# A change to a kernel

A Trainium2 kernel in raw Bass. Each change is traced through the code before it is run; then its result is given, and at the end why.

## The inputs

From the reference program:

~~~python
kernel_name = 'mk_conv_seq_d2_conv_nhwc512_r4_1cea1b'
~~~

The reference program's inputs, by name, type and shape:

~~~text
x: float32 [4, 16, 16, 128]
L0_conv_wf: float32 [128, 16]
L0_conv_bf: float32 [16]
L0_conv_wg: float32 [128, 16]
L0_conv_bg: float32 [16]
L0_conv_wh: float32 [128, 64]
L0_conv_bh: float32 [64]
L0_conv_wo: float32 [64, 128]
L0_conv_bo: float32 [128]
L0_conv_gamma: float32 [1]
L0_conv_wc: float32 [256, 128]
L0_conv_bc: float32 [128]
L0_conv_bn_scale: float32 [128]
L0_conv_bn_bias: float32 [128]
L0_conv_bn_mean: float32 [128]
L0_conv_bn_var: float32 [128]
L1_conv_w_q: float32 [128, 128]
L1_conv_b_q: float32 [128]
L1_conv_w_k: float32 [128, 128]
L1_conv_b_k: float32 [128]
L1_conv_w_v: float32 [128, 128]
L1_conv_b_v: float32 [128]
L1_conv_w_o: float32 [128, 128]
L1_conv_b_o: float32 [128]
~~~

## The kernel

This version passes the check below.

~~~python
from contextlib import ExitStack
import numpy as np
import concourse.bass as bass
from concourse import mybir
ALU = mybir.AluOpType
ACT = mybir.ActivationFunctionType
F32 = mybir.dt.float32
AX = mybir.AxisListType
P = 128
B, H, W, C = 4, 16, 16, 128
N = H * W
T = N // P
D0 = C // 8
DH = C // 2
HEADS, D = 8, 16
HALF, J = 2, 4
G = C // D
I, E = 4, 2
PIX = N // HEADS
PH, PW = H // 2, W // 2
POOLED = PH * PW
PP = POOLED // HEADS
M = G * PP
Q = 32
VW = D + 1
EPS = 1e-3
WARM = 5
TEMP = float(np.sqrt(D))
FIRST = {"wfg": 48, "bf": 1, "bg": 1, "var": 1, "x0": N}
PREP = {"wo_t": DH, "wc1": C, "wc2": C, "wh_t": C, "gamma": 1, "bc": 1, "bo": 1, "bh": 1, "bn_scale": 1,
        "bn_bias": 1, "bn_mean": 1, "ident": P}
KV = 2 * E * D + D
LATE = {"wkv": G * KV, "wq": C, "wo1": C, "bq": I, "bk": M, "bv": D, "inv_count": POOLED, "bo1": 1}
def columns(fields):
    at, out = 0, {}
    for name, width in fields.items():
        out[name] = slice(at, at + width)
        at += width
    return out, at
def build(nc, first_d, x_d, prep_d, late_d, out_t):
    with ExitStack() as ctx:
        def sb(name, *shape):
            return ctx.enter_context(nc.sbuf_tensor(name, [P, *shape], F32))
        def bank(name):
            return ctx.enter_context(nc.psum_tensor(name, [P, 512], F32))
        def sem(name):
            return ctx.enter_context(nc.semaphore(name))
        at_f, n_f = columns(FIRST)
        at_p, n_p = columns(PREP)
        at_l, n_l = columns(LATE)
        first, prep, late = sb("first", n_f), sb("prep", n_p), sb("late", n_l)
        def f_(name, rows=slice(0, P)):
            return first[rows, at_f[name]]
        def p_(name, rows=slice(0, P)):
            return prep[rows, at_p[name]]
        def l_(name, rows=slice(0, P)):
            return late[rows, at_l[name]]
        ident = p_("ident")
        x_rest = sb("x_rest", B - 1, N)
        f = sb("f", B, N)
        g = sb("g", B, N)
        wow = sb("wow", C)
        w3 = sb("w3", C)
        wsum = sb("wsum", C)
        var_eps, neg_half, rstd, bn_scale, bn_const, bn_mid, bn_bias = (
            sb(n, 1) for n in ("var_eps", "neg_half", "rstd", "bn_scale", "bn_const", "bn_mid", "bn_bias"))
        val0 = sb("val0", B, T, C)
        nmax0, sum0, rsum0 = sb("nmax0", B, T), sb("sum0", B, T), sb("rsum0", B, T)
        p0 = sb("p0", B, T, N)
        p0n = sb("p0n", B, T, N)
        pt0 = sb("pt0", B, T, T, P)
        y = sb("y", B, H + 1, W)
        xp_sum = sb("xp_sum", B, PH, PW)
        xp = sb("xp", B, POOLED)
        q_raw = sb("q_raw", B, N)
        q_heads = sb("q_heads", B, HALF, I, PIX)
        k_rows = sb("k_rows", B, HALF, J, M)
        k_heads = sb("k_heads", B, HALF, E, J, M)
        v_t = sb("v_t", B, HEADS, M)
        v_heads = sb("v_heads", B, HEADS // 2, 2, VW)
        max1 = sb("max1", B, HALF, E * J)
        d1 = sb("d1", B, HALF, E * J, M)
        p1 = sb("p1", B, HALF, E * J * M)
        pt1 = sb("pt1", B, HALF, 4, P)
        rsum1 = sb("rsum1", B, HALF * E * J)
        o_rows = sb("o_rows", B, HALF, J, E, D)
        o_cols = sb("o_cols", B, N)
        res = sb("res", B, N)
        warm, warm_exp = sb("warm", P), sb("warm_exp", 1)
        bk_fg, bk_y, bk_o, bk_k = bank("bk_fg"), bank("bk_y"), bank("bk_o"), bank("bk_k")
        bk_s0 = [bank("bk_s0a"), bank("bk_s0b")]
        bk_s1 = [bank("bk_s1a"), bank("bk_s1b")]
        wow_at, w3_at, c_at = slice(0, C), slice(C, 2 * C), slice(2 * C, 2 * C + 1)
        v0_ps = bk_y[:, 0:T * C]
        v1_ps = bk_y[:, 448:512]
        o_ps = bk_o[:, 0:HALF * E * J * VW]
        V0 = 2 * E * D
        first_in, x_in, prep_in, late_in = sem("first_in"), sem("x_in"), sem("prep_in"), sem("late_in")
        warm_clear, fg_clear, y_clear, k_clear, v_clear, v_ones = (
            sem("warm_clear"), sem("fg_clear"), sem("y_clear"), sem("k_clear"), sem("v_clear"), sem("v_ones"))
        wsum_made, wow_ps, wow_kept, w3_ps, w3_kept, c_kept = (
            sem("wsum_made"), sem("wow_ps"), sem("wow_kept"), sem("w3_ps"), sem("w3_kept"), sem("c_kept"))
        rstd_inputs, rstd_ready, bn_ready, dve_step = sem("rstd_inputs"), sem("rstd_ready"), sem("bn_ready"), sem("dve_step")
        fg_ps, f_kept, g_dve, g_act = sem("fg_ps"), sem("f_kept"), sem("g_dve"), sem("g_act")
        v0_done, v0_kept = sem("v0_done"), sem("v0_kept")
        s0_ps, max0_ready, exp0_done = sem("s0_ps"), sem("max0_ready"), sem("exp0_done")
        rsum0_ready, p0_dve, p0_pool = sem("rsum0_ready"), sem("p0_dve"), sem("p0_pool")
        pt0_ps, pt0_kept, y_ps, y_kept = sem("pt0_ps"), sem("pt0_kept"), sem("y_ps"), sem("y_kept")
        pooled, q_ps, q_turned, q_kept = sem("pooled"), sem("q_ps"), sem("q_turned"), sem("q_kept")
        kv_ps, k_biased, k_dve, k_act, vt_kept, v_ps_done, v_kept = (
            sem("kv_ps"), sem("k_biased"), sem("k_dve"), sem("k_act"), sem("vt_kept"), sem("v_ps_done"),
            sem("v_kept"))
        s1_ps, sub1_done, exp1_done, pt1_ps, pt1_kept, o_ps_done = (
            sem("s1_ps"), sem("sub1_done"), sem("exp1_done"), sem("pt1_ps"), sem("pt1_kept"), sem("o_ps_done"))
        o_kept, o_turned, res_ps, res_kept, stored = (sem("o_kept"), sem("o_turned"), sem("res_ps"),
                                                      sem("res_kept"), sem("stored"))
        def image(b):
            return f_("x0") if b == 0 else x_rest[:, b - 1, :]
        BLOCKS = [(e, j) for e in range(E) for j in range(J)]
        ACT_BLOCKS = 4
        DVE_IMAGES = 1
        def spread_block(b, e, j):
            return (k_heads[j * Q:(j + 1) * Q, b, :, e, j, :], k_rows[e * Q:(e + 1) * Q, b, :, j, :])
        block = ctx.enter_context(nc.Block())
        @block.sync
        def _(sp):
            sp.dma_start(first[:], first_d).then_inc(first_in, 16)
            sp.dma_start(prep[:], prep_d).then_inc(prep_in, 16)
            sp.dma_start(x_rest[:].rearrange("c b n -> c (b n)"), x_d).then_inc(x_in, 16)
            sp.dma_start(late[:], late_d).then_inc(late_in, 16)
            for b in range(B):
                sp.wait_ge(res_kept, b + 1)
                sp.dma_start(out_t[:, b * N:(b + 1) * N], res[:, b, :]).then_inc(stored, 16)
            sp.wait_ge(stored, 16 * B)
        @block.gpsimd
        def _(pool):
            nc.gpsimd.memset(f[:], 0.0).then_inc(fg_clear, 1)
            nc.gpsimd.memset(g[:], 0.0).then_inc(fg_clear, 1)
            nc.gpsimd.memset(neg_half[:], -0.5).then_inc(rstd_inputs, 1)
            pool.wait_ge(first_in, 16)
            nc.gpsimd.tensor_scalar(var_eps[:], f_("var"), EPS, None, ALU.add).then_inc(rstd_inputs, 1)
            pool.wait_ge(rstd_inputs, 2)
            nc.gpsimd.tensor_tensor(rstd[:], var_eps[:], neg_half[:], ALU.pow).then_inc(rstd_ready, 1)
            pool.wait_ge(prep_in, 16)
            nc.gpsimd.tensor_tensor(wsum[:], p_("wc1"), p_("wc2"), ALU.add).then_inc(wsum_made, 1)
            nc.gpsimd.memset(y[:, :, H, :], 0.0).then_inc(y_clear, 1)
            nc.gpsimd.memset(k_heads[:], 0.0).then_inc(k_clear, 1)
            nc.gpsimd.memset(v_heads[:], 0.0).then_inc(v_clear, 1)
            pool.wait_ge(v_clear, 1)
            for s in range(2):
                nc.gpsimd.memset(v_heads[64 * s:64 * s + 64, :, :, s, D:VW], 1.0).then_inc(v_ones, 1)
            pool.wait_ge(v_ones, 2)
            def norm_0(b, t):
                pool.wait_ge(rsum0_ready, T * (b - DVE_IMAGES) + t + 1)
                nc.gpsimd.tensor_tensor(p0n[:, b, t, :], p0[:, b, t, :], rsum0[:, b, t:t + 1].to_broadcast([P, N]),
                                        ALU.mult).then_inc(p0_pool, 1)
            def bias_q(b):
                if b == 0:
                    pool.wait_ge(late_in, 16)
                pool.wait_ge(q_turned, b + 1)
                nc.gpsimd.tensor_tensor(q_heads[:, b], q_raw[:, b, :].rearrange("c (s i p) -> c s i p", s=HALF, i=I),
                                        l_("bq").unsqueeze(1).unsqueeze(3).to_broadcast([P, HALF, I, PIX]),
                                        ALU.add).then_inc(q_kept, 1)
            for b in range(B):
                if b + 1 < B:
                    norm_0(b + 1, 0)
                    norm_0(b + 1, 1)
                bias_q(b)
        @block.tensor
        def _(pe):
            mm, turn = nc.tensor.matmul, nc.tensor.transpose
            def project_fg(b):
                pe.wait_ge(x_in if b else first_in, 16)
                if b >= 1:
                    pe.wait_ge(f_kept, b)
                    wait_g(b)
                if b >= 2:
                    pe.wait_ge(q_turned, b - 1)
                if b >= 3:
                    pe.wait_ge(res_kept, b - 2)
                mm(bk_fg[0:48, 0:N], f_("wfg"), image(b), start=True, stop=True).then_inc(fg_ps, 1)
            def wait_g(images):
                pe.wait_ge(g_dve, min(images, DVE_IMAGES))
                if images > DVE_IMAGES:
                    pe.wait_ge(g_act, images - DVE_IMAGES)
            def weights_1():
                pe.wait_ge(prep_in, 16)
                mm(bk_y[0:DH, wow_at], p_("wo_t"), p_("wc1"), start=True, stop=True).then_inc(wow_ps, 1)
            def weights_2():
                pe.wait_ge(wow_kept, 1)
                mm(bk_y[:, w3_at], p_("wh_t", slice(0, DH)), wow[0:DH, :], start=True, stop=True)
                mm(bk_y[:, c_at], p_("wc1"), p_("bo"), start=True, stop=False)
                mm(bk_y[:, c_at], wow[0:DH, :], p_("bh", slice(0, DH)), start=False, stop=True).then_inc(w3_ps, 1)
            def values_0(b):
                if b == 0:
                    pe.wait_ge(w3_kept, 1)
                    pe.wait_ge(c_kept, 1)
                else:
                    pe.wait_ge(y_kept, b)
                for t in range(T):
                    last = mm(v0_ps[:, t * C:(t + 1) * C], image(b)[:, t * P:(t + 1) * P], w3[:], start=True, stop=True)
                last.then_inc(v0_done, 1)
            def scores_0(b, t):
                if t == 0:
                    if b == 0:
                        pe.wait_ge(fg_clear, 2)
                    pe.wait_ge(f_kept, b + 1)
                    wait_g(b + 1)
                if b >= 1:
                    pe.wait_ge(pt0_kept, T * (b - 1) + t + 1)
                mm(bk_s0[t][:, 0:N], g[:, b, t * P:(t + 1) * P], f[:, b, :], start=True, stop=True).then_inc(s0_ps, 1)
            def turn_0(b, t):
                if b == 0:
                    pe.wait_ge(prep_in, 16)
                if b < DVE_IMAGES:
                    pe.wait_ge(p0_dve, T * b + t + 1)
                else:
                    pe.wait_ge(p0_pool, T * (b - DVE_IMAGES) + t + 1)
                for m in range(T):
                    last = turn(bk_s0[t][:, m * P:(m + 1) * P], p0n[:, b, t, m * P:(m + 1) * P], ident)
                last.then_inc(pt0_ps, 1)
            def conv_0(b):
                if b == 0:
                    pe.wait_ge(wsum_made, 1)
                else:
                    pe.wait_ge(v_kept, 2 * b)
                pe.wait_ge(v0_kept, b + 1)
                mm(bk_y[:, 0:N], wsum[:], image(b), start=True, stop=False)
                pe.wait_ge(pt0_kept, T * (b + 1))
                for m in range(T):
                    last = mm(bk_y[:, 0:N].rearrange("c (t n) -> c t n", t=T), val0[:, b, m, :], pt0[:, b, :, m, :],
                              start=False, stop=(m == T - 1))
                last.then_inc(y_ps, 1)
            def queries(b):
                if b == 0:
                    pe.wait_ge(late_in, 16)
                pe.wait_ge(f_kept, min(b + 2, B))
                wait_g(min(b + 2, B))
                if b >= 2:
                    pe.wait_ge(res_kept, b - 1)
                pe.wait_ge(y_kept, b + 1)
                for s in range(HALF):
                    pixels = y[:, b, s * H // 2:(s + 1) * H // 2, :].rearrange("c h w -> c (h w)")
                    last = mm(bk_fg[:, s * P:(s + 1) * P], pixels, l_("wq"), start=True, stop=True)
                last.then_inc(q_ps, 1)
            def keys_values(b):
                pe.wait_ge(pooled, b + 1)
                if b >= 1:
                    pe.wait_ge(k_biased, b)
                    pe.wait_ge(vt_kept, b)
                out = bk_k[0:KV, :].rearrange("c (h g p) -> c h g p", h=HEADS, g=G)
                for gk in range(G):
                    last = mm(out[:, :, gk, :], l_("wkv")[:, gk * KV:(gk + 1) * KV], xp[:, b, :], start=True, stop=True)
                last.then_inc(kv_ps, 1)
            def turn_values(b):
                pe.wait_ge(vt_kept, b + 1)
                pe.wait_ge(v0_kept, min(b + 2, B))
                pe.wait_ge(y_kept, b + 1)
                for k in range(HEADS // 2):
                    last = turn(v1_ps[:, k * D:(k + 1) * D],
                                v_t[V0:V0 + D, b, 2 * k:2 * k + 2, :].rearrange("c h m -> c (h m)"),
                                ident[V0:V0 + D, V0:V0 + D])
                last.then_inc(v_ps_done, 1)
            def scores_1(b, s):
                pe.wait_ge(q_kept, b + 1)
                pe.wait_ge(k_dve, b + 1)
                pe.wait_ge(k_act, b + 1)
                if b >= 1:
                    pe.wait_ge(pt1_kept, HALF * (b - 1) + s + 1)
                mm(bk_s1[s][:, :], q_heads[:, b, s].rearrange("c i p -> c (i p)"),
                   k_heads[:, b, s].rearrange("c e j m -> c (e j m)"), start=True, stop=True).then_inc(s1_ps, 1)
            def turn_1(b, s):
                pe.wait_ge(exp1_done, HALF * b + s + 1)
                for k in range(4):
                    last = turn(bk_s1[s][:, k * P:(k + 1) * P], p1[:, b, s, k * P:(k + 1) * P], ident)
                last.then_inc(pt1_ps, 1)
            def attend_1(b, s):
                pe.wait_ge(v_kept, 2 * (b + 1))
                if b >= 1:
                    pe.wait_ge(o_kept, HALF * b)
                pe.wait_ge(pt1_kept, HALF * b + s + 1)
                for k in range(4):
                    at = (s * 4 + k) * 2 * VW
                    last = mm(o_ps[:, at:at + 2 * VW], pt1[:, b, s, k, :],
                              v_heads[:, b, s * 2 + k % 2].rearrange("m h v -> m (h v)"), start=True, stop=True)
                last.then_inc(o_ps_done, 1)
            def conv_1(b):
                pe.wait_ge(o_turned, b + 1)
                pe.wait_ge(q_turned, min(b + 2, B))
                mm(bk_fg[:, 0:N], l_("wo1"), o_cols[:, b, :], start=True, stop=True).then_inc(res_ps, 1)
            def warm_up():
                pe.wait_ge(warm_clear, 1)
                for _ in range(WARM):
                    mm(bk_k[:, 0:P], warm[:], warm[:], start=True, stop=True)
            warm_up()
            project_fg(0)
            weights_1()
            scores_0(0, 0)
            scores_0(0, 1)
            weights_2()
            values_0(0)
            turn_0(0, 0)
            turn_0(0, 1)
            project_fg(1)
            conv_0(0)
            scores_0(1, 0)
            scores_0(1, 1)
            values_0(1)
            keys_values(0)
            queries(0)
            for b in range(B):
                turn_values(b)
                if b >= 1:
                    conv_1(b - 1)
                if b + 1 < B:
                    turn_0(b + 1, 0)
                    turn_0(b + 1, 1)
                scores_1(b, 0)
                if b + 2 < B:
                    project_fg(b + 2)
                scores_1(b, 1)
                if b + 1 < B:
                    conv_0(b + 1)
                turn_1(b, 0)
                if b + 2 < B:
                    scores_0(b + 2, 0)
                    scores_0(b + 2, 1)
                    values_0(b + 2)
                turn_1(b, 1)
                if b + 1 < B:
                    keys_values(b + 1)
                    queries(b + 1)
                attend_1(b, 0)
                attend_1(b, 1)
            conv_1(B - 1)
        @block.scalar
        def _(act):
            sc = nc.scalar
            def keep_f(b):
                act.wait_ge(fg_ps, b + 1)
                if b == 0:
                    act.wait_ge(fg_clear, 2)
                sc.activation(f[0:D0, b, :], bk_fg[0:D0, 0:N], ACT.Identity, bias=f_("bf", slice(0, D0))).then_inc(f_kept, 1)
            def keep_g(b):
                act.wait_ge(fg_ps, b + 1)
                sc.activation(g[0:D0, b, :], bk_fg[32:32 + D0, 0:N], ACT.Identity,
                              bias=f_("bg", slice(32, 32 + D0))).then_inc(g_act, 1)
            def keep_v0(b):
                act.wait_ge(v0_done, b + 1)
                sc.copy(val0[:, b].rearrange("m t c -> m (t c)"), v0_ps).then_inc(v0_kept, 1)
            def exp_0(b, t):
                act.wait_ge(max0_ready, T * b + t + 1)
                sc.activation(p0[:, b, t, :], bk_s0[t][:, 0:N], ACT.Exp, bias=nmax0[:, b, t:t + 1],
                              scale=1.0, accum_out=sum0[:, b, t:t + 1]).then_inc(exp0_done, 1)
            def keep_pt0(b, t):
                act.wait_ge(pt0_ps, T * b + t + 1)
                sc.copy(pt0[:, b, t].rearrange("m k n -> m (k n)"), bk_s0[t][:, 0:N]).then_inc(pt0_kept, 1)
            def norm_relu(b):
                act.wait_ge(y_ps, b + 1)
                if b == 0:
                    act.wait_ge(bn_ready, 1)
                sc.activation(y[:, b, 0:H, :].rearrange("c h w -> c (h w)"), bk_y[:, 0:N], ACT.Relu,
                              bias=bn_bias[:], scale=bn_scale[:]).then_inc(y_kept, 1)
            def keep_vt(b):
                act.wait_ge(kv_ps, b + 1)
                sc.copy(v_t[V0:V0 + D, b].rearrange("c h m -> c (h m)"), bk_k[V0:V0 + D, :]).then_inc(vt_kept, 1)
            def spread_keys(b):
                act.wait_ge(k_biased, b + 1)
                if b == 0:
                    act.wait_ge(k_clear, 1)
                for e, j in BLOCKS[:ACT_BLOCKS]:
                    last = sc.copy(*spread_block(b, e, j))
                last.then_inc(k_act, 1)
            def exp_1(b, s):
                act.wait_ge(sub1_done, HALF * b + s + 1)
                sc.activation(p1[:, b, s, :], d1[:, b, s].rearrange("n h m -> n (h m)"), ACT.Exp,
                              scale=1.0 / TEMP).then_inc(exp1_done, 1)
            def keep_pt1(b, s):
                act.wait_ge(pt1_ps, HALF * b + s + 1)
                sc.copy(pt1[:, b, s].rearrange("m k n -> m (k n)"), bk_s1[s][:, :]).then_inc(pt1_kept, 1)
            act.wait_ge(warm_clear, 1)
            sc.activation(warm_exp[:], warm[:, 0:1], ACT.Exp)
            keep_f(0)
            exp_0(0, 0)
            exp_0(0, 1)
            keep_v0(0)
            keep_pt0(0, 0)
            keep_pt0(0, 1)
            keep_f(1)
            keep_g(1)
            norm_relu(0)
            exp_0(1, 0)
            exp_0(1, 1)
            keep_v0(1)
            for b in range(B):
                spread_keys(b)
                keep_vt(b)
                if b + 1 < B:
                    keep_pt0(b + 1, 0)
                    keep_pt0(b + 1, 1)
                if b + 2 < B:
                    keep_f(b + 2)
                exp_1(b, 0)
                if b + 2 < B:
                    keep_g(b + 2)
                if b + 1 < B:
                    norm_relu(b + 1)
                exp_1(b, 1)
                keep_pt1(b, 0)
                if b + 2 < B:
                    exp_0(b + 2, 0)
                keep_pt1(b, 1)
                if b + 2 < B:
                    exp_0(b + 2, 1)
                    keep_v0(b + 2)
        @block.vector
        def _(dve):
            v = nc.vector
            steps = [0]
            def step(ins):
                steps[0] += 1
                ins.then_inc(dve_step, 1)
                dve.wait_ge(dve_step, steps[0])
            def keep_g(b):
                dve.wait_ge(fg_ps, b + 1)
                if b == 0:
                    dve.wait_ge(fg_clear, 2)
                v.tensor_scalar(g[0:D0, b, :], bk_fg[32:32 + D0, 0:N], f_("bg", slice(32, 32 + D0)), None,
                                ALU.add).then_inc(g_dve, 1)
            def max_0(b, t):
                dve.wait_ge(s0_ps, T * b + t + 1)
                v.tensor_reduce(nmax0[:, b, t:t + 1], bk_s0[t][:, 0:N], AX.X, ALU.max, negate=True).then_inc(max0_ready, 1)
            def norm_0(b, t):
                dve.wait_ge(exp0_done, T * b + t + 1)
                step(v.reciprocal(rsum0[:, b, t:t + 1], sum0[:, b, t:t + 1]))
                v.tensor_scalar(p0n[:, b, t, :], p0[:, b, t, :], rsum0[:, b, t:t + 1], None,
                                ALU.mult).then_inc(p0_dve, 1)
            def rsum_0(b, t):
                dve.wait_ge(exp0_done, T * b + t + 1)
                v.reciprocal(rsum0[:, b, t:t + 1], sum0[:, b, t:t + 1]).then_inc(rsum0_ready, 1)
            def pool_1(b):
                dve.wait_ge(y_kept, b + 1)
                if b == 0:
                    dve.wait_ge(y_clear, 1)
                v.tensor_reduce(xp_sum[:, b, :, 0:PW - 1], windows(y, b, 0, PW - 1, 3), AX.XY, ALU.add)
                step(v.tensor_reduce(xp_sum[:, b, :, PW - 1:PW], windows(y, b, PW - 1, 1, 2), AX.XY, ALU.add))
                v.tensor_tensor(xp[:, b, :], xp_sum[:, b].rearrange("c h w -> c (h w)"), l_("inv_count"),
                                ALU.mult).then_inc(pooled, 1)
            def turn_q(b):
                dve.wait_ge(q_ps, b + 1)
                v.transpose(q_raw[:, b, :], bk_fg[:, 0:N]).then_inc(q_turned, 1)
            def bias_keys(b):
                dve.wait_ge(kv_ps, b + 1)
                step_k = v.tensor_tensor(
                    k_rows[0:V0, b].rearrange("c s j m -> c (s j) m"), bk_k[0:V0, :].rearrange("c (h m) -> c h m", m=M),
                    l_("bk", slice(0, V0)).unsqueeze(1).to_broadcast([V0, HEADS, M]), ALU.add)
                step_k.then_inc(k_biased, 1)
            def spread_keys(b):
                dve.wait_ge(k_biased, b + 1)
                if b == 0:
                    dve.wait_ge(k_clear, 1)
                for e, j in BLOCKS[ACT_BLOCKS:]:
                    last = v.tensor_copy(*spread_block(b, e, j))
                last.then_inc(k_dve, 1)
            def keep_v(b):
                dve.wait_ge(v_ps_done, b + 1)
                if b == 0:
                    dve.wait_ge(v_ones, 2)
                for s in range(2):
                    r = slice(64 * s, 64 * s + 64)
                    v.tensor_tensor(v_heads[r, b, :, s, 0:D], v1_ps[r, :].rearrange("m (k v) -> m k v", v=D),
                                    l_("bv", r).unsqueeze(1).to_broadcast([64, HEADS // 2, D]),
                                    ALU.add).then_inc(v_kept, 1)
            def max_sub_1(b, s):
                dve.wait_ge(s1_ps, HALF * b + s + 1)
                sc1 = bk_s1[s][:].rearrange("n (h m) -> n h m", m=M)
                step(v.tensor_reduce(max1[:, b, s, :], sc1, AX.X, ALU.max))
                v.tensor_tensor(d1[:, b, s], sc1, max1[:, b, s, :].unsqueeze(2).to_broadcast([P, E * J, M]),
                                ALU.subtract).then_inc(sub1_done, 1)
            def norm_1(b, s):
                dve.wait_ge(o_ps_done, HALF * b + s + 1)
                if s == 0:
                    dve.wait_ge(o_ps_done, HALF * (b + 1))
                o = o_ps.rearrange("n (s e j v) -> n s e j v", s=HALF, e=E, j=J)
                if s == 0:
                    step(v.reciprocal(rsum1[:, b, :], o_ps.rearrange("n (h v) -> n h v", v=VW)[:, :, D]))
                r = rsum1[:, b, :].rearrange("n (s e j) -> n s e j", s=HALF, e=E)
                v.tensor_tensor(o_rows[:, b, s].rearrange("n j e v -> n e j v"), o[:, s, :, :, 0:D],
                                r[:, s].unsqueeze(3).to_broadcast([P, E, J, D]), ALU.mult).then_inc(o_kept, 1)
            def turn_o(b):
                dve.wait_ge(o_kept, HALF * (b + 1))
                v.transpose(o_cols[:, b, :], o_rows[:, b].rearrange("n s j e v -> n (s j e v)")).then_inc(o_turned, 1)
            def result(b):
                dve.wait_ge(res_ps, b + 1)
                v.scalar_tensor_tensor(out=res[:, b, :], in0=bk_fg[:, 0:N], scalar=l_("bo1"),
                                       in1=y[:, b, 0:H, :].rearrange("c h w -> c (h w)"), op0=ALU.add,
                                       op1=ALU.add).then_inc(res_kept, 1)
            v.memset(warm[:], 0.0).then_inc(warm_clear, 1)
            keep_g(0)
            dve.wait_ge(wow_ps, 1)
            v.tensor_copy(wow[0:DH, :], bk_y[0:DH, wow_at]).then_inc(wow_kept, 1)
            dve.wait_ge(prep_in, 16)
            dve.wait_ge(rstd_ready, 1)
            v.tensor_tensor(bn_scale[:], rstd[:], p_("bn_scale"), ALU.mult)
            max_0(0, 0)
            max_0(0, 1)
            dve.wait_ge(w3_ps, 1)
            v.tensor_scalar(w3[:], bk_y[:, w3_at], p_("gamma"), None, ALU.mult).then_inc(w3_kept, 1)
            v.tensor_scalar(bn_const[:], bk_y[:, c_at], p_("gamma"), p_("bc"), ALU.mult, ALU.add).then_inc(c_kept, 1)
            norm_0(0, 0)
            norm_0(0, 1)
            dve.wait_ge(c_kept, 1)
            step(v.tensor_tensor(bn_mid[:], bn_const[:], p_("bn_mean"), ALU.subtract))
            v.tensor_scalar(bn_bias[:], bn_mid[:], bn_scale[:], p_("bn_bias"), ALU.mult, ALU.add).then_inc(bn_ready, 1)
            max_0(1, 0)
            dve.wait_ge(late_in, 16)
            for b in range(B):
                pool_1(b)
                if b + 1 < B:
                    max_0(b + 1, 1)
                    rsum_0(b + 1, 0)
                if b + 1 < B:
                    rsum_0(b + 1, 1)
                bias_keys(b)
                turn_q(b)
                spread_keys(b)
                if b >= 1:
                    norm_1(b - 1, 0)
                    norm_1(b - 1, 1)
                    turn_o(b - 1)
                keep_v(b)
                max_sub_1(b, 0)
                if b >= 1:
                    result(b - 1)
                max_sub_1(b, 1)
                if b + 2 < B:
                    max_0(b + 2, 0)
            norm_1(B - 1, 0)
            norm_1(B - 1, 1)
            turn_o(B - 1)
            result(B - 1)
def windows(y, b, at, n, wide):
    start = y[:, b, 0, 2 * at:2 * at + 1]
    return bass.AP(start.tensor, start.offset, [start.ap[0], (2 * W, PH), (2, n), (W, 3), (1, wide)])
_IN = ["first", "x_rest", "prep", "late"]
def packed(fields, given):
    at, n = columns(fields)
    out = np.zeros((P, n), np.float32)
    for name, a in given.items():
        out[:a.shape[0], at[name]] = a
    return out
def kernel(**inputs):
    import concourse.bacc as bacc
    from concourse.bass_utils import run_bass_kernel_spmd
    a = {k: np.asarray(v) for k, v in inputs.items()}
    l0 = {k[8:]: v for k, v in a.items() if k.startswith("L0_conv_")}
    l1 = {k[8:]: v for k, v in a.items() if k.startswith("L1_conv_")}
    def none(*shape):
        return np.zeros(shape, np.float32)
    def col(v):
        return v.reshape(-1, 1)
    sides = [np.array([3] * (n - 1) + [2]) for n in (PH, PW)]
    x_t = a["x"].reshape(B * N, C).T
    wk, wv = (l1[n].reshape(C, G, D) for n in ("w_k", "w_v"))
    bk = np.repeat(l1["b_k"].reshape(G, D).T, PP, 1)
    given = {
        "first": packed(FIRST, {
            "wfg": np.concatenate([l0["wf"], none(C, 32 - D0), l0["wg"]], 1), "bf": col(l0["bf"]),
            "bg": np.concatenate([none(32, 1), col(l0["bg"])]), "var": col(l0["bn_var"]), "x0": x_t[:, :N]}),
        "prep": packed(PREP, {
            "wo_t": l0["wo"].T, "wc1": l0["wc"][:C], "wc2": l0["wc"][C:], "wh_t": l0["wh"].T,
            "gamma": np.broadcast_to(l0["gamma"].reshape(1, 1), (P, 1)), "bc": col(l0["bc"]), "bo": col(l0["bo"]),
            "bh": col(l0["bh"]), "bn_scale": col(l0["bn_scale"]), "bn_bias": col(l0["bn_bias"]),
            "bn_mean": col(l0["bn_mean"]), "ident": np.eye(P, dtype=np.float32)}),
        "late": packed(LATE, {
            "wkv": np.concatenate([wk, none(C, G, D), none(C, G, D), wk, wv], 2).reshape(C, G * KV),
            "wq": l1["w_q"], "wo1": l1["w_o"], "bq": np.tile(l1["b_q"].reshape(I, E * D).T, (J, 1)),
            "bk": np.concatenate([bk, none(D, M), none(D, M), bk]),
            "bv": np.tile(np.repeat(l1["b_v"].reshape(G, D), PP, 0), (2, 1)),
            "inv_count": np.broadcast_to((1.0 / np.outer(*sides)).reshape(1, POOLED), (P, POOLED)),
            "bo1": col(l1["b_o"])}),
    }
    arrays = {**given, "x_rest": np.ascontiguousarray(x_t[:, N:])}
    nc = bacc.Bacc("TRN2", target_bir_lowering=False, num_devices=1)
    args = [nc.dram_tensor(f"in_{k}", arrays[k].shape, F32, kind="ExternalInput").ap() for k in _IN]
    out = nc.dram_tensor("out_t", (C, B * N), F32, kind="ExternalOutput").ap()
    build(nc, *args, out)
    r = run_bass_kernel_spmd(nc, [{f"in_{k}": arrays[k] for k in _IN}], core_ids=[0])
    return np.ascontiguousarray(r.results[0]["out_t"].T).reshape(B, H, W, C)
~~~

## The check

Each version is built for the chip and then run in the instruction-level simulator with its race detector on. The run must end, and the outputs must be finite and agree with the reference within bounds. A version can fail by a data race, a semaphore race, a deadlock, NaN or inf, wrong values, a read of memory that it has not written, or a refusal by the build. The simulator fills memory that was never written with NaN and refuses most reads of bytes that still belong to an earlier tile.

## Change 1, to the kernel above

~~~diff
--- before.py
+++ after.py
@@ -176,8 +176,6 @@
                     wait_g(b)
                 if b >= 2:
                     pe.wait_ge(q_turned, b - 1)
-                if b >= 3:
-                    pe.wait_ge(res_kept, b - 2)
                 mm(bk_fg[0:48, 0:N], f_("wfg"), image(b), start=True, stop=True).then_inc(fg_ps, 1)
             def wait_g(images):
                 pe.wait_ge(g_dve, min(images, DVE_IMAGES))
@@ -287,6 +285,8 @@
             def conv_1(b):
                 pe.wait_ge(o_turned, b + 1)
                 pe.wait_ge(q_turned, min(b + 2, B))
+                pe.wait_ge(f_kept, min(b + 3, B))
+                wait_g(min(b + 3, B))
                 mm(bk_fg[:, 0:N], l_("wo1"), o_cols[:, b, :], start=True, stop=True).then_inc(res_ps, 1)
             def warm_up():
                 pe.wait_ge(warm_clear, 1)
@@ -309,16 +309,16 @@
             keys_values(0)
             queries(0)
             for b in range(B):
-                turn_values(b)
-                if b >= 1:
-                    conv_1(b - 1)
                 if b + 1 < B:
                     turn_0(b + 1, 0)
                     turn_0(b + 1, 1)
                 scores_1(b, 0)
+                turn_values(b)
                 if b + 2 < B:
                     project_fg(b + 2)
                 scores_1(b, 1)
+                if b >= 1:
+                    conv_1(b - 1)
                 if b + 1 < B:
                     conv_0(b + 1)
                 turn_1(b, 0)
@@ -528,8 +528,8 @@
                     norm_1(b - 1, 0)
                     norm_1(b - 1, 1)
                     turn_o(b - 1)
+                max_sub_1(b, 0)
                 keep_v(b)
-                max_sub_1(b, 0)
                 if b >= 1:
                     result(b - 1)
                 max_sub_1(b, 1)
~~~

### Trace

1. The diff, hunk by hunk.
 - `project_fg` loses `pe.wait_ge(res_kept, b - 2)` for b = 3. It writes `bk_fg`.
 - `conv_1(b)` gains `f_kept >= min(b + 3, B)` and `wait_g(min(b + 3, B))`. It also writes `bk_fg`.
 - In the PE loop, `turn_values(b)` moves behind `scores_1(b, 0)` (bank `bk_y`), and `conv_1(b - 1)` moves behind `project_fg(b + 2)` and `scores_1(b, 1)`.
 - In the DVE loop, `max_sub_1(b, 0)` and `keep_v(b)` swap.

2. The writers of `bk_fg` in new PE order: fg0, fg1, q0; trip 0: fg2, q1; trip 1: fg3, res0, q2; trip 2: res1, q3; trip 3: res2; then res3. Here fgN is `project_fg(N)`, qN is `queries(N)` and resN is `conv_1(N)`. Before the change res0 preceded fg3.

3. Does the removed `res_kept` wait leave fg3 exposed? It held fg3 until result(0) had read res0. Now res0 comes after fg3, so there is nothing for it to protect. The writer before fg3 is q1, and `q_turned >= 2` covers its reader. The removal closes.

4. Does fg3 survive until its readers finish? The readers are ACT's `keep_f(3)` (`bk_fg[0:D0, 0:N]`) and `keep_g(3)` (`bk_fg[32:32 + D0, 0:N]`), both in ACT trip 1. Each `keep_f` adds 1 to `f_kept`: image 0 gives 1, image 2 gives 3, image 3 gives 4. With `DVE_IMAGES = 1`, `keep_g(3)` brings `g_act` to 3.

5. In trip 1 the PE calls `conv_1(0)`. The added lines evaluate to `f_kept >= 3` and `wait_g(3)`, that is `g_dve >= 1` and `g_act >= 2`. Those values mean image 2 is kept. `project_fg(3)` already waited for exactly `f_kept >= 3` and `wait_g(3)`, so the added lines hold nothing back. Image 3 would show as 4 and 3.

6. Could another wait order res0 behind the reads of fg3?
 - `o_turned >= 1` comes from `turn_o(0)`, fed by `norm_1(0, *)` and `attend_1(0, *)`, which the PE issued before fg3.
 - `q_turned >= 2` is q1's reader, also before fg3.
 - `scores_1(1, 1)`, between the two, waits `q_kept >= 2`, `k_dve >= 2`, `k_act >= 2`, `pt1_kept >= 2`. ACT's `spread_keys(1)` raises `k_act` to 2 before it reaches `keep_f(3)`.
 None of these follows `keep_f(3)` or `keep_g(3)`.

7. In ACT trip 1, `keep_g(3)` stands behind `exp_1(1, 0)`, which needs `sub1_done >= 3` from `max_sub_1(1, 0)`, queued on DVE after `turn_o(0)`. The PE is released by `turn_o(0)` itself, so res0's write to all 128 partitions of columns 0:256 can land before or during the read. Both touch the same bank and quadrants. The Trainium skill's PSUM page says a TensorE write against a ScalarE read there is not arbitrated and collides.

8. Other trips: res1 evaluates to `f_kept >= 4`, with fg3 the last projection; q2 also waits for all four images and `res_kept >= 1`, and q3 for `res_kept >= 2`. res2 waits `q_turned >= 4`; res3's `o_turned >= 4` follows `result(2)` on DVE, strict FIFO by the TensorE page. These close.

9. Does moving `turn_values` break `bk_y`? It keeps `vt_kept`, `v0_kept >= min(b + 2, B)` and `y_kept >= b + 1`, and still precedes `conv_0(b + 1)`, which waits `v_kept >= 2(b + 1)`. This closes.

10. Can the new orders deadlock first? DVE's `max_sub_1(0, 0)` needs `scores_1(0, 0)`, issued before `turn_values(0)`; `keep_v(0)` then meets its transposes. In trip 1 `scores_1(1, 0)` needs `pt1_kept >= 1`, from ACT trip 0. `result(0)` needs res0, whose `o_turned` comes earlier on DVE. `conv_0(2)` needs `v_kept >= 4`, which `keep_v(1)` supplies before `result(0)`. ACT reaches `keep_f(3)` after `keep_pt0(2, *)`, fed at the top of PE trip 1. No cycle appears.

11. Operands and shapes are unchanged, so the build has nothing new to refuse. The expected failure is an unordered pair on `bk_fg`: `conv_1(0)` writing against `keep_f(3)` and `keep_g(3)` reading. Wrong values for image 3 would be its consequence, but the race is met first and needs no particular schedule to exist.

Verdict before the run: it fails with a data race (chance of passing: 3 in 100).

### Result

The version failed with a data race.

~~~text
PsumBankConflict: PSUM bank conflict (core 0): Activation READ(bk_fg) and the earlier PE WRITE(bk_fg) both use PSUM bank 0, partitions 0-31, and nothing orders them: the earlier instruction is PE instruction #92 and engine Activation is only synchronized with PE instructions through #90.
Prior Instruction I-289 :  PE Matmult wait:S[g_act]>=2 out=[dt.float32@bk_fg_set:[[512, 128], [1, 256]]] in=[dt.float32@o_cols_set:[[1024, 128], [1, 256]], dt.float32@late_set+768:[[1045, 128], [1, 128]]] start_tensor_calc=True stop_tensor_calc=True tile_size=(128, 128) tile_position=(0, 0)  update:S[res_ps]++1
Current Instruction I-552 : ACT Activation wait:S[fg_ps]>=4 out=[dt.float32@f_set+768:[[1024, 16], [1, 256]]] in=[dt.float32@bk_fg_set:[[512, 16], [1, 256]], dt.float32@first_set+48:[[307, 16], [1, 1]], 1, 0] func=ActivationFunctionType.Identity  update:S[f_kept]++1
~~~

## Trying a fix

Steps 4 to 7 found it: I-289 is `conv_1(0)`, PE #92, waiting `g_act` >= 2; I-552 is `keep_f(3)`, waiting `fg_ps` >= 4. A repair can make `conv_1(0)` wait for image 3, `f_kept` >= 4 and `g_act` >= 3, hence `b + 4`.

~~~diff
--- before.py
+++ after.py
@@ -286,6 +286,6 @@
                 pe.wait_ge(o_turned, b + 1)
                 pe.wait_ge(q_turned, min(b + 2, B))
-                pe.wait_ge(f_kept, min(b + 3, B))
-                wait_g(min(b + 3, B))
+                pe.wait_ge(f_kept, min(b + 4, B))
+                wait_g(min(b + 4, B))
                 mm(bk_fg[:, 0:N], l_("wo1"), o_cols[:, b, :], start=True, stop=True).then_inc(res_ps, 1)
             def warm_up():
~~~

Both ACT reads of the last projection now precede `conv_1(0)`. The new risk is a deadlock: `keep_g(3)` follows `exp_1(1, 0)`, which needs `max_sub_1(1, 0)`. That needs `scores_1(1, 0)`, issued earlier on PE, and it stands before `result(0)` on DVE, so nothing circular appears. The counts reach exactly 4 and 3. The other writers of `bk_fg` keep their waits; a second fault hidden by the first seems unlikely. Chance of passing: 94 in 100.

The patched version passed the check.

The pass confirms that `conv_1(0)` can wait for both ACT reads of image 3 without a deadlock in the simulator; the patched version was not run on a chip. The patch cures the fault and keeps every move of the change. Only b = 0 gets new counts, since `min` already gave 4 for later images. It gives up an overlap: `conv_1(0)`, and `conv_0(2)` queued behind it, now stand behind `keep_g(3)`.

## Why change 1 failed

The deciding rule is the message's: two engines on one PSUM bank and the same partitions need an order. Before the change, `conv_1(0)` preceded `project_fg(3)`, which waited on `res_kept` until the result was read. A chip would be harmed if the accesses meet: the Trainium skill's PSUM page says such a collision raises an error, and even without overlap a late read would take the wrong product (not run).

The trace in hindsight. The trace's forecast of a data race was right. Step 5 decided it: `f_kept >= 3` and `g_act >= 2` cover image 2, while the data at risk is image 3's. Step 6 rightly ruled out the other waits.

Step 8's "q2 also waits for all four images" holds: `min(b + 2, B)` is 4 there.

The failing run settles steps 4 and 7 for `keep_f(3)`. The message does not name `keep_g(3)`; by the code it was exposed in the same way, and no run tested it alone. The pass of the patched version, with the same queue orders and higher counts for `conv_1(0)`, supports step 10's finding of no deadlock in the simulator.

To carry over. When a matmul moves behind another writer of the same PSUM bank, evaluate each wait's count for that trip and check that the waits together, directly or through a chain of other waits, cover every reader of the last write, not only the readers of the write before it.
